# A change to a kernel

A Trainium2 kernel in raw Bass. Each change is traced through the code before it is run; then its result is given, and at the end why.

## The inputs

From the reference program:

~~~python
kernel_name = 'mk_conv_preact_d4_conv_nchw512_r2_b0df36'
~~~

The reference program's inputs, by name, type and shape:

~~~text
x: float32 [2, 256, 32, 32]
L0_conv_dw_w: float32 [256, 1, 3, 3]
L0_conv_dw_b: float32 [256]
L0_conv_ln_g: float32 [256]
L0_conv_ln_b: float32 [256]
L0_conv_off_w: float32 [256, 288]
L0_conv_off_b: float32 [288]
L0_conv_mask_w: float32 [256, 144]
L0_conv_mask_b: float32 [144]
L0_conv_in_w: float32 [256, 256]
L0_conv_in_b: float32 [256]
L0_conv_out_w: float32 [256, 256]
L0_conv_out_b: float32 [256]
L1_conv_w_pw1: float32 [512, 256]
L1_conv_w_pw2: float32 [256, 512]
L1_conv_star_scale: float32 [1]
L1_conv_star_bias: float32 [1]
L1_conv_rw_fc1_w: float32 [128, 256, 1, 1]
L1_conv_rw_fc1_b: float32 [128]
L1_conv_rw_conv_w: float32 [128, 128, 1, 1]
L1_conv_rw_conv_b: float32 [128]
L1_conv_rw_fc2_w: float32 [2048, 128, 1, 1]
L1_conv_rw_fc2_b: float32 [2048]
L1_conv_sp_fc1_w: float32 [128, 256, 3, 3]
L1_conv_sp_fc1_b: float32 [128]
L1_conv_sp_fc2_w: float32 [2048, 128, 3, 3]
L1_conv_sp_fc2_b: float32 [2048]
L1_conv_complex_weights: float32 [32, 17, 4, 2]
L1_conv_spatial_weights: float32 [32, 32, 4]
L2_conv_w_qkv: float32 [768, 256]
L2_conv_w_dw: float32 [768, 1, 5, 5]
L2_conv_w_pw: float32 [768, 8, 1, 1]
L2_conv_w_proj: float32 [256, 512]
L2_conv_bn_gamma: float32 [256]
L2_conv_bn_beta: float32 [256]
L2_conv_bn_mean: float32 [256]
L2_conv_bn_var: float32 [256]
L3_conv_dw_w: float32 [256, 1, 3, 3]
L3_conv_dw_b: float32 [256]
L3_conv_bn1_g: float32 [256]
L3_conv_bn1_b: float32 [256]
L3_conv_bn1_m: float32 [256]
L3_conv_bn1_v: float32 [256]
L3_conv_pw_w: float32 [256, 256, 1, 1]
L3_conv_pw_b: float32 [256]
L3_conv_bn2_g: float32 [256]
L3_conv_bn2_b: float32 [256]
L3_conv_bn2_m: float32 [256]
L3_conv_bn2_v: float32 [256]
~~~

## The kernel

This version passes the check below. Parts that the changes do not touch are left out, as marked.

~~~python
from contextlib import ExitStack
import numpy as np
import concourse.bass as bass
from concourse import mybir
F32 = mybir.dt.float32
I32 = mybir.dt.int32
BF16 = mybir.dt.bfloat16
ALU = mybir.AluOpType
ACT = mybir.ActivationFunctionType
AX = mybir.AxisListType
B, C, H, W = 2, 256, 32, 32
PIX = H * W
P = 128
HALVES = C // P
COLS = B * PIX
# ... lines 16 to 18 left out
CHUNKS = COLS // BANK
G, K2 = 16, 9
XX = W // 2
NOM = 3 * G * K2
GH = G // HALVES
CG = C // G
XG = XX * GH
NPT = K2 * XG
ND = 5
# ... lines 28 to 52 left out
DW_ACC = {(0, 0): 4, (1, 0): 0, (1, 1): 2}
# ... lines 54 to 56 left out
PSUM_WEIGHTS = 16
POOL_IN_FIRST_HALF = (19, 21, 24)
# ... lines 59 to 62 left out
        self.engine, self.sem, self.n = engine, sem, 0
    def add(self, ins):
        ins.then_inc(self.sem, 1)
        self.n += 1
        return self.n
# ... lines 68 to 72 left out
def channel_columns():
    names, at = {}, 0
    for name, width in (("dw0_w", 18), ("dw0_b", 2), ("ln_g", 2), ("ln_b", 2), ("out_b", 2),
# ... lines 76 to 78 left out
        names[name] = (at, at + width)
        at += width
    return names, at
def mixer_kernel(nc, x_in, out, w, xpad_dram, general_dram):
    cv_at, cv_n = channel_columns()
    with ExitStack() as ctx:
# ... lines 85 to 88 left out
        psum = ctx.enter_context(nc.psum_tensor("psum", [P, 8, BANK], F32))
        def words(at, n):
            assert at + n <= arena_words, (at, n)
            return arena[:, at:at + n]
# ... lines 93 to 96 left out
        X = take(HALVES * COLS).rearrange("p (h b q) -> p h b q", h=HALVES, b=B)
        Z = take(HALVES * B * HP * HP).rearrange("p (i y x) -> p i y x", y=HP, x=HP)
        z_base = HALVES * COLS
# ... lines 100 to 126 left out
        s_gn_sd, s_gn_coef, s_z = sem("gn_sd"), sem("gn_coef"), sem("z_padded_written")
        s_zc = sem("z_unpadded_written")
        s_zb = sem("z_border_zero")
        s_x_new = sem("x_updated")
        s_dve, s_pool = sem("dve_steps"), sem("pool_steps")
        s_out = sem("output_stored")
        o = L
        inw = words(o, 512).rearrange("p (k c) -> p k c", k=2); o += 512
        omw = words(o, 2 * NOM).rearrange("p (k c) -> p k c", k=2); o += 2 * NOM
        outw = words(o, 512).rearrange("p (k c) -> p k c", k=2); o += 512
        inb = words(o, C); o += C
        omb = words(o, NOM); o += NOM
        XSc = words(o, (XX + 4) * C).rearrange("p (x c) -> p x c", c=C); o += (XX + 4) * C
        XSd = words(o, 4 * (XX + 4) * P).rearrange("p (d x c) -> p d x c", d=4, c=P); o += 4 * (XX + 4) * P
        r1 = o; o += 2 * HALVES * COLS
        Zc = words(o, HALVES * COLS).rearrange("p (i q) -> p i q", q=PIX)
        OM = words(o, XX * NOM).rearrange("p (x o) -> p x o", o=NOM); o += XX * NOM
        mask = words(o, 2 * NPT).rearrange("p (h k g) -> p h k g", h=2, k=K2); o += 2 * NPT
# ... lines 145 to 151 stand in the diff
        dw_tmp = [words(wd_at + PIX * j, PIX) for j in range(3)]
        tap0 = words(wd_at + 3 * PIX, 9 * P).rearrange("p (a m) -> p a m", a=9)
        s_taps, s_dwt, s_dwb = sem("dw_tap_matrices"), sem("dw_by_tensor"), sem("dw_bias_added")
        s_dwp, s_dwa = sem("dw_tap_products"), sem("dw_tap_products_added")
        g1cm = words(r1, HALVES * COLS).rearrange("p (h x q) -> p h x q", h=HALVES, x=XX)
        hats = words(r1, 6 * NPT).rearrange("p (a k g) -> p a k g", a=6, k=K2)
        wk = [words(r1 + 6 * NPT, NPT), mask[:, 0].rearrange("p k g -> p (k g)")]
# ... lines 159 to 170 stand in the diff
        s_shz = sem("shift_border_zero")
        s_x1 = sem("x1_ready")
        s_lnv, s_lnsd = sem("ln_var"), sem("ln_sd")
        s_x1t, s_x1n = sem("x1_turned"), sem("x1_normalised")
        s_back, s_g1 = sem("x1n_turned_back"), sem("gelu_done")
        s_om, s_ome = sem("offset_mask_ready"), sem("offset_mask_evacuated")
        s_lgs, s_exp = sem("mask_logits_shifted"), sem("mask_exp")
        s_amax = sem("offset_amax")
        s_habs, s_mask, s_general = sem("hat_values"), sem("mask_ready"), sem("general_path_done")
        s_hat = [sem(f"hats_ready_{hf}") for hf in range(2)]
        s_wd = [sem(f"displacement_weights_{hf}") for hf in range(2)]
        s_pd, s_pp = sem("product_by_dve"), sem("product_by_pool")
        s_acc = sem("product_accumulated")
        s_outT, s_op, s_halo = sem("sampled_evacuated"), sem("out_projected"), sem("halo_columns")
        s_gen, s_gstep = sem("general_dma"), sem("general_step")
        o = L
        fc1w = words(o, 2 * P).rearrange("p (k c) -> p k c", k=2); o += 2 * P
        convw = words(o, P); o += P
# ... lines 189 to 204 left out
        sr_act = words(o, COLS); o += COLS
        Zc1 = words(o, HALVES * COLS).rearrange("p (i q) -> p i q", q=PIX)
# ... lines 207 to 237 left out
        ya = [words(z_base + 512 * j, 512) for j in range(2)]
        yb = [words(z_base + 1024 + 512 * j, 512) for j in range(2)]
        y_w = [words(z_base + 2048 + 512 * j, 512) for j in range(2)]
        spec = [at.rearrange("p (a c) -> p a c", a=2) for at in
                (words(z_base + 3072, 1024), words(z_base + 4096, 1024), sr_act[:, 0:1024], sr_act[:, 1024:2048],
# ... lines 243 to 245 left out
        Zc2 = words(z_base, HALVES * COLS).rearrange("p (i q) -> p i q", q=PIX)
        spare_tmp = words(z_base + HALVES * COLS, 1024)
        rden = words(z_base + HALVES * COLS, BANK)
        qkvw = words(o, 2 * 768).rearrange("p (k c) -> p k c", k=2)
        num_s = [words(at, BANK) for at in (o, o + BANK)]; o += 1536
        num_s1 = num_s + [words(z_base + BANK * j, BANK) for j in range(6)]
        pwm = words(o, QKV_TILES * HALF).rearrange("p (t m) -> p t m", t=QKV_TILES); o += QKV_TILES * HALF
        EARLY_MATRICES, LATE_MATRIX = [0, 2, 4, 1, 5], 3
        pwt_at = {LATE_MATRIX: z_base + 3 * PIX}
# ... lines 255 to 267 left out
        flat = [words(o + COLS * t, COLS) for t in range(QKV_TILES)]; o += QKV_TILES * COLS
        tile_pad = B * QROW * QROW
        local = [words(o, COLS), flat[0], words(o + COLS, COLS), flat[1], words(o + 2 * COLS, COLS),
                 words(padq_at, COLS)]; o += 3 * COLS
        att = [flat[2], flat[3], words(padq_at + 2 * tile_pad, COLS), words(padq_at + 3 * tile_pad, COLS)]
# ... lines 273 to 303 left out
        early_tmp = [local[2][:, 0:PIX], local[2][:, PIX:COLS], spare_tmp]
# ... lines 305 to 312 left out
        def filter_tap(eng, t, b, a):
            wt = col("dw2_w", t * K5 + a)
            if a == TENSOR_TAPS[t]:
                return eng.tensor_scalar(filter_acc, tap_view(t, a, b), wt, None, ALU.mult)
# ... lines 317 to 319 left out
            return eng.scalar_tensor_tensor(dst, tap_view(t, a, b), wt, filter_acc, ALU.mult, ALU.add)
# ... lines 321 to 323 left out
        h3 = words(o, HALVES * COLS).rearrange("p (i q) -> p i q", q=PIX); o += HALVES * COLS
        o3 = words(o, HALVES * COLS).rearrange("p (i q) -> p i q", q=PIX); o += HALVES * COLS
        pk = small[:, 424:440].rearrange("p (a i) -> p a i", a=4)
        tap3_tmp = [words(o + 1024 * j, 1024) for j in range(2)]; o += 2048
        s_w3, s_dw3, s_h3 = sem("l3_weights_loaded"), sem("l3_dw_by_dve"), sem("l3_hidden")
        L0_PRODUCTS = 9
        s_kept, s_pw3, s_o3 = sem("l3_pruned"), sem("l3_pointwise"), sem("l3_result")
        acc3 = psum[:, 6:8, :].rearrange("p t (y x) -> p (t y) x", x=W)
        def tap3_view(i, tap):
            dy, dx = divmod(tap, 3)
            return Z[:, i, PAD - 1 + dy:PAD - 1 + dy + H, PAD - 1 + dx:PAD - 1 + dx + W]
        def filter3(eng, i, tap):
            dst = h3[:, i, :].rearrange("p (y x) -> p y x", y=H)
            wt = col("dw3_w", i // 2 * 9 + tap)
            if tap == 0:
                return eng.tensor_scalar(acc3, tap3_view(i, tap), wt, None, ALU.mult)
            if i == 3:
                return eng.scalar_tensor_tensor(dst, tap3_view(i, tap), wt, dst, ALU.mult, ALU.add)
            return eng.scalar_tensor_tensor(dst if tap == 8 else acc3, tap3_view(i, tap), wt, acc3, ALU.mult, ALU.add)
        ORDER = [2, 1, 3, 0, 4]
# ... lines 344 to 365 stand in the diff
            src = XSc[:, i:i + XX, hf * P:(hf + 1) * P] if j == 2 else XSd[:, j - (j > 2), i:i + XX, :]
# ... lines 367 to 385 stand in the diff
            dy, dx = divmod(tap, 3)
            return Z[:, 2 * k + b, PAD - 1 + dy:PAD - 1 + dy + H, PAD - 1 + dx:PAD - 1 + dx + W]
        def dw_sum(k, b):
            at = DW_ACC[k, b]
            return psum[:, at:at + 2, :].rearrange("p t (y x) -> p (t y) x", x=W)
        gen_x, gen_y, gen_hy, gen_w = (words(wd_at + NPT * j, NPT).rearrange("p (k g) -> p k g", k=K2) for j in range(4))
        gen_src, gen_acc = prods[0], prods[1]
        gen_tmp = gen_src[:, 0:NPT].rearrange("p (k g) -> p k g", k=K2)
        gen_dy, gen_dx = small[:, 440:441], small[:, 441:442]
        def restart(pool):
            pool.dma_reset(range(s_gen.num, s_gen.num + 1))
            pool.sem_clear(s_gen)
        def hat(me, g, out_, at, centre):
            me.link(g.tensor_scalar(out_, at, centre, None, ALU.subtract))
            me.link(g.tensor_scalar(gen_tmp, out_, 0.0, None, ALU.max))
            me.link(g.tensor_scalar(out_, out_, 0.0, None, ALU.min))
            me.link(g.tensor_tensor(out_, out_, gen_tmp, ALU.subtract))
            me.link(g.tensor_scalar(out_, out_, 1.0, 0.0, ALU.add, ALU.max))
        def general_path(pool, g, any_beyond):
            with pool.If(any_beyond > 0):
# ... lines 406 to 408 left out
                blank = xpad_dram.rearrange("b y x c -> (b y x c)").rearrange("(n p q) -> n p q", p=P, q=XX * P)
                for n in range(blank.shape[0]):
                    g.dma_start(blank[n], gen_acc).then_inc(s_gen, 16)
                    pool.wait_ge(s_gen, 16 * (n + 1))
                for b in range(B):
                    for s_ in range(2):
                        rows = XSc[b * 64 + s_:(b + 1) * 64:2, PAD:PAD + XX, :]
                        g.dma_start(xpad_dram[b, REACH:REACH + H, REACH + XX * s_:REACH + XX * (s_ + 1), :], rows).then_inc(s_gen, 16)
                        pool.wait_ge(s_gen, 16 * (blank.shape[0] + 1 + 2 * b + s_))
                restart(pool)
                pool.sem_clear(s_gstep)
                offs = OM[:, :, 0:2 * G * K2].rearrange("p x (h g k a) -> p h a k x g", h=2, g=GH, k=K2)
                for hf in range(HALVES):
                    me = Steps(pool, s_gstep)
                    for k in range(K2):
                        for a_, dst in ((0, gen_x), (1, gen_y)):
                            shift = float((k // 3, k % 3)[a_] - 1)
                            me.add(g.tensor_scalar(dst[:, k].rearrange("p (x g) -> p x g", g=GH), offs[:, hf, a_, k], shift, None, ALU.add))
# ... lines 427 to 429 left out
                    with pool.Fori(0, 2 * REACH) as i:
# ... lines 431 to 436 left out
                        with pool.Fori(0, 2 * REACH) as j:
# ... lines 438 to 443 left out
                            for b in range(B):
                                for s_ in range(2):
                                    src = xpad_dram[b, bass.ds(i, H), bass.ds(j + XX * s_, XX), hf * P:(hf + 1) * P]
# ... lines 447 to 449 left out
                            weight = gen_w[:, 0].rearrange("p (x g) -> p x g", g=GH).unsqueeze(3).to_broadcast([P, XX, GH, CG])
                            term = gen_src.rearrange("p (x g c) -> p x g c", g=GH, c=CG)
                            me.link(g.tensor_tensor(term, term, weight, ALU.mult))
# ... lines 453 to 458 left out
        def add_general(pool, g, any_beyond, n):
            with pool.If(any_beyond > 0):
                g.dma_start(prods[n % NB], general_dram[plan[n][0]], accum_op=ALU.add).then_inc(s_gen, 16)
# ... lines 462 to 465 left out
        def _(sp):
# ... lines 467 to 472 left out
            sp.dma_start(head_mask, w["head_mask"]).then_inc(s_const, 16)
            sp.dma_start(small[:, 96:103], w["small_consts"]).then_inc(s_const, 16)
            sp.dma_start(inw, w["in_w"].rearrange("(k p) c -> p k c", p=P)).then_inc(s_w0, 16)
            sp.dma_start(inb, w["in_b"].partition_broadcast(P)).then_inc(s_w0, 16)
            sp.dma_start(omw[:, :, 0:2 * G * K2], w["off_w"].rearrange("(k p) c -> p k c", p=P)).then_inc(s_w0, 16)
            sp.dma_start(omw[:, :, 2 * G * K2:], w["mask_w"].rearrange("(k p) c -> p k c", p=P)).then_inc(s_w0, 16)
            sp.dma_start(omb[:, 0:2 * G * K2], w["off_b"].partition_broadcast(P)).then_inc(s_w0, 16)
            sp.dma_start(omb[:, 2 * G * K2:], w["mask_b"].partition_broadcast(P)).then_inc(s_w0, 16)
            sp.dma_start(outw, w["out_w"].rearrange("(k p) c -> p k c", p=P)).then_inc(s_w0, 16)
            sp.wait_ge(s_xpe, 8)
            sp.wait_ge(s_shz, 2)
            sp.dma_start(XSc[1::2, 0:PAD], XSc[0::2, XX:XX + PAD]).then_inc(s_halo, 16)
            sp.dma_start(XSc[0::2, PAD + XX:], XSc[1::2, PAD:2 * PAD]).then_inc(s_halo, 16)
            sp.wait_ge(s_halo, 32)
            for hf in range(HALVES):
                for a, j in enumerate(ORDER[1:]):
                    if hf:
                        sp.wait_ge(s_acc, ND * (a + 2))
# ... lines 491 to 497 stand in the diff
            sp.dma_start(convw, w["conv_w"]).then_inc(s_w1, 16)
            sp.dma_start(dft, w["dft"]).then_inc(s_w1, 16)
            sp.dma_start(craw, w["spectra"]).then_inc(s_craw, 16)
            sp.dma_start(ccoef, w["spectra_coef"]).then_inc(s_craw, 16)
            sp.dma_start(sp1w, w["sp1_w"].rearrange("(k p) t c -> p k t c", p=P)).then_inc(s_w1b, 16)
            sp.dma_start(spw, w["spatial_w"]).then_inc(s_w1b, 16)
            sp.dma_start(fc2b.rearrange("p f n -> p (f n)"), w["fc2_b"]).then_inc(s_w1b, 16)
            sp.dma_start(pw2w, w["pw2_w"].rearrange("(k p) c -> p k c", p=P)).then_inc(s_w1b, 16)
            for c in range(3):
                sp.dma_start(chunk_at[c], w["fc2_w"][c]).then_inc(s_str[c], 16)
            for b in range(B):
                for t in range(WT):
                    sp.wait_ge(s_f1e, WT * b + t + 1)
                    sp.dma_start(w["bounce"][0, b, :, t, :], U[b][:, t, :]).then_inc(s_uo[b], 16)
            for b in range(B):
                sp.wait_ge(s_uo[b], 16 * WT)
                if b == 0:
# ... lines 515 to 538 left out
            for n, i in enumerate((0, 2, 1, 3)):
# ... lines 540 to 544 left out
        def _(pe):
# ... lines 546 to 561 left out
            for n in range(8):
# ... lines 563 to 566 left out
                for u in range(2):
                    for k in range(HALVES):
                        lhs = Zc[:, 2 * k:2 * k + 2, :].rearrange("p b q -> p (b q)")[:, 2 * n + u::XX]
# ... lines 570 to 572 left out
            for t in range(8):
# ... lines 574 to 577 left out
                for u in range(2):
                    for k in range(HALVES):
                        m = pe.transpose(psum[:, t, u * C + k * P:u * C + (k + 1) * P],
                                         x1cm[:, k, 2 * t + u::XX], ident)
                m.then_inc(s_x1t, 1)
            for t in range(8):
                q, k = divmod(t, 2)
                pe.wait_ge(s_x1n, 4 * (q + 1))
                for u in range(4):
                    m = pe.transpose(psum[:, t, u * P:(u + 1) * P], x1n[:, 4 * q + u, k * P:(k + 1) * P], ident)
                m.then_inc(s_back, 1)
            for t in range(XX):
                pe.wait_ge(s_g1, max(2 * (t // 4 + 1), t % 8 + 1))
                if t >= 8:
                    pe.wait_ge(s_ome, t - 7)
                for k in range(HALVES):
                    m = pe.matmul(psum[:, t % 8, 0:NOM], g1cm[:, k, t, :], omw[:, k], start=(k == 0), stop=(k == 1))
                m.then_inc(s_om, 1)
            pe.wait_ge(s_ome, XX)
            opened = set()
            for n in range(9):
                ky, kx = divmod(n, 3)
# ... lines 600 to 606 stand in the diff
                m.then_inc(s_wka, 1)
            pe.wait_ge(s_wd[0], 1)
            for n, (hf, j, i) in enumerate(plan):
                first, last = n % (ND * ND) == 0, n % (ND * ND) == ND * ND - 1
                if by_pool[n]:
                    pe.wait_ge(s_pp, upto_pool[n])
                else:
                    pe.wait_ge(s_pd, upto_dve[n])
                for xx in range(XX):
                    m = pe.matmul(psum[:, 4 * hf + xx // 4, xx % 4 * P:(xx % 4 + 1) * P], prods[n % NB][:, xx * P:(xx + 1) * P],
                                  ident, start=(first and xx % 4 == 0), stop=last, is_transpose=True, skip_group_check=True)
                m.then_inc(s_acc, 1)
            pe.wait_ge(s_outT, 8)
            for t in range(8):
                mh, q = divmod(t, 4)
                for k in range(HALVES):
                    m = pe.matmul(psum[:, t, :], outw[:, k, mh * P:(mh + 1) * P],
                                  outT[:, k, 4 * q:4 * q + 4, :], start=(k == 0), stop=(k == 1))
# ... lines 625 to 629 left out
            for c in range(CHUNKS):
                for k in range(HALVES):
# ... lines 632 to 636 left out
            for i in range(TILES + 3):
                if i < TILES:
# ... lines 639 to 643 left out
                    for k in range(HALVES):
# ... lines 645 to 664 left out
            for c in range(CHUNKS):
                b, yh = divmod(c, 2)
                for k in range(HALVES):
# ... lines 668 to 732 left out
            for i in range(TILES + 1):
                if 2 <= i < TILES:
                    spatial_weight(i)
                if i >= 1:
# ... lines 737 to 751 left out
                    if n % 4 == 3:
                        pe.wait_ge(s_o1e, n + 1)
                        pe.wait_ge(s_i2e, TILES)
                        for mh in range(HALVES):
# ... lines 756 to 766 left out
            for i in range(QKV_TILES * CHUNKS):
# ... lines 768 to 771 left out
                for k in range(HALVES):
# ... lines 773 to 807 left out
            def numerator(src, queries, s_):
# ... lines 809 to 812 left out
                elif src == 0:
# ... lines 814 to 818 left out
            def spread(src, s_):
# ... lines 820 to 825 left out
                elif src:
# ... lines 827 to 829 left out
            def local_set(i):
                n = next(n for n in range(len(Y_UNITS)) if i < sets_before[n + 1])
                (t, b), tap = Y_UNITS[n], i - sets_before[n]
                if tap == 0:
                    pe.wait_ge(s_pwm, (EARLY_MATRICES + [LATE_MATRIX]).index(t) + 1)
                    if n >= 2:
                        pe.wait_ge(s_yqe, n - 1)
                    elif n == 1:
# ... lines 838 to 845 left out
            def local_rest(n):
# ... lines 847 to 849 left out
                else:
                    pe.wait_ge(s_dwd, 2 * DVE_TILES.index(t) + b + 1)
# ... lines 852 to 885 left out
            def project(c, ks):
                for mh in range(HALVES):
# ... lines 888 to 919 left out
            for b in range(B):
                pe.wait_ge(s_kept, 2 * (b + 1))
                for mh in range(HALVES):
                    for c in range(2):
                        for k in range(HALVES):
# ... lines 925 to 928 left out
        def _(dve):
# ... lines 930 to 983 left out
            def evacuate_xproj(n):
                dve.wait_ge(s_xp, n + 1)
                v.tensor_tensor(XSc[:, PAD + 2 * n:PAD + 2 * n + 2, :], psum[:, XPROJ_BANKS[n % 4], :].rearrange("p (x c) -> p x c", c=C),
                                inb.unsqueeze(1).to_broadcast([P, 2, C]), ALU.add).then_inc(s_xpe, 1)
            after_first = 0
            for k, b in DW_ORDER:
                for tap in range(PE_TAPS.get((k, b), 0), 9):
                    if (k, b) != DW_ORDER[0] and tap == PE_TAPS[k, b]:
                        dve.wait_ge(s_dwb, b + 1)
                    elif tap:
# ... lines 994 to 1014 left out
            for t in range(XX):
# ... lines 1016 to 1018 left out
            for t in range(XX):
# ... lines 1020 to 1026 left out
            for t in range(XX):
                v.tensor_scalar(x1n[:, t, :], tiles[:, t, :], ln_rs[:, t:t + 1], ln_nb[:, t:t + 1],
                                ALU.mult, ALU.add).then_inc(s_x1n, 1)
            logits = OM[:, :, 2 * G * K2:].rearrange("p x (h g k) -> p h x g k", h=2, k=K2)
            for part in range(2):
                xs = slice(8 * part, 8 * part + 8)
                for t in range(8 * part, 8 * part + 8):
                    dve.wait_ge(s_om, t + 1)
                    v.tensor_tensor(OM[:, t, :], psum[:, t % 8, 0:NOM], omb, ALU.add).then_inc(s_ome, 1)
                dve.wait_ge(s_ome, 8 * (part + 1))
                me.add(v.tensor_reduce(amax_part[:, part:part + 1], OM[:, xs, 0:2 * G * K2], AX.XY, ALU.max, apply_absolute_value=True))
                for hf in range(2):
                    n = me.add(v.tensor_reduce(sm_t[:, hf].rearrange("p (x g) -> p x g", g=GH)[:, xs], logits[:, hf, xs], AX.X, ALU.max))
# ... lines 1040 to 1042 left out
                for hf in range(2):
                    v.tensor_tensor(mask_x[:, hf, :, xs], logits[:, hf, xs].rearrange("p x g k -> p k x g"),
                                    sm_t[:, hf].rearrange("p (x g) -> p x g", g=GH)[:, xs].unsqueeze(1).to_broadcast([P, K2, 8, GH]),
                                    ALU.subtract).then_inc(s_lgs, 1)
            for hf in range(2):
# ... lines 1048 to 1050 left out
                v.tensor_tensor(mask[:, hf], mask[:, hf], sm_t[:, hf].unsqueeze(1).to_broadcast([P, K2, XG]), ALU.mult).then_inc(s_mask, 1)
# ... lines 1052 to 1054 left out
            for ky in range(3):
                n = me.add(v.scalar_tensor_tensor(hats[:, 3 + ky], hats[:, 3 + ky], within, mask[:, 0], ALU.mult, ALU.mult))
            me.upto(n)
            for n in range(9):
                ky, kx = divmod(n, 3)
                if n >= 2:
                    dve.wait_ge(s_wka, n - 1)
                v.tensor_tensor(wk[n % 2], hats[:, 3 + ky].rearrange("p k g -> p (k g)"),
                                hats[:, kx].rearrange("p k g -> p (k g)"), ALU.mult).then_inc(s_wk, 1)
            dve.wait_ge(s_wka, 9)
            for n in range(len(plan)):
                if not by_pool[n]:
                    await_product_inputs(dve, n)
                    product(v, n).then_inc(s_pd, 1)
            for t in range(8):
# ... lines 1070 to 1074 left out
                xv = X[:, mh].rearrange("p b (r x) -> p x (b r)", x=XX)[:, 4 * q:4 * q + 4, :]
# ... lines 1076 to 1097 left out
            for c in range(CHUNKS):
# ... lines 1099 to 1101 left out
                for dx, (lo, hi) in enumerate(span):
                    n = me.add(v.tensor_reduce(rsums[:, dx, b, rows], hidden[:, b, rows, lo:hi], AX.X, ALU.add))
            me.upto(n)
            for dy, (lo, hi) in enumerate(span):
                n = me.add(v.tensor_reduce(means[:, 1 + 3 * dy:4 + 3 * dy, 2:4], rsums[:, :, :, lo:hi], AX.X, ALU.add))
# ... lines 1107 to 1114 left out
            v.tensor_tensor(logits1, logits1, lg_max.unsqueeze(1).to_broadcast([P, NF, 16]), ALU.subtract).then_inc(s_rl, 1)
# ... lines 1116 to 1118 left out
            me.link(v.tensor_tensor(logits1, logits1, lg_rec.unsqueeze(1).to_broadcast([P, NF, 16]), ALU.mult))
# ... lines 1120 to 1123 left out
            for g_, j in enumerate(ROUTE_PART):
# ... lines 1125 to 1137 left out
            def update_x1(m):
                b, q = divmod(m, 2)
                for mh in range(HALVES):
# ... lines 1141 to 1155 left out
            def mask_products(src):
                for b in range(B):
                    dve.wait_ge(s_vk, src * TILES + WT * (b + 1) if src else TILES)
                    v.tensor_tensor(vkm[:, src, b], vk_sum(src, b).rearrange("p (g m) -> p g m", g=2),
                                    head_mask.unsqueeze(1).to_broadcast([P, 2, P]), ALU.mult).then_inc(s_vkm, 1)
# ... lines 1161 to 1175 left out
            for t in DVE_TILES:
                for b in range(B):
                    dve.wait_ge(s_qp, CHUNKS * Q_ORDER.index(t) + 2 * (b + 1))
                    for tap in range(TENSOR_TAPS[t], K5):
                        if tap > TENSOR_TAPS[t]:
                            me.upto(tap_n)
                        elif (t, b) != (DVE_TILES[0], 0):
                            dve.wait_ge(s_dwd, 2 * DVE_TILES.index(t) + b)
# ... lines 1184 to 1202 left out
            for j in range(5):
# ... lines 1204 to 1210 left out
                if j >= 1:
                    b, q = divmod(j - 1, 2)
                    for mh in range(HALVES):
# ... lines 1214 to 1221 left out
            def keep_flags(a_, i, data, thresh):
                me.link(v.tensor_reduce(pk[:, 2 * a_, i:i + 1], data, AX.X, ALU.max))
                me.link(v.tensor_scalar(pk[:, 2 * a_ + 1, i:i + 1], pk[:, 2 * a_, i:i + 1], thresh, None, ALU.is_ge))
                return pk[:, 2 * a_ + 1, i:i + 1]
            def keep_hidden(a_, i):
                dve.wait_ge(s_h3, a_ + 1)
                keep = keep_flags(0, i, h3[:, i, :], DW_THRESH)
                v.tensor_scalar(h3[:, i, :], h3[:, i, :], keep, None, ALU.mult).then_inc(s_kept, 1)
            for i in (0, 1):
                for tap in range(9):
                    if tap:
                        me.upto(tap_n)
                    elif i:
# ... lines 1235 to 1248 left out
            for a_, i in enumerate((0, 2, 1, 3)):
                dve.wait_ge(s_o3, a_ + 1)
# ... lines 1251 to 1254 left out
        def _(act):
# ... lines 1256 to 1279 left out
            for tap in range(max(PE_TAPS.values())):
                ins = a.activation(tap0[:, tap, :], ident, ACT.Copy, scale=col("dw0_w", 9 + tap))
# ... lines 1282 to 1285 left out
            def tap_product(tap):
# ... lines 1287 to 1291 left out
                else:
                    ins = a.activation(dst, tap_image(0, 1, tap), ACT.Copy, scale=col("dw0_w", tap))
                ins.then_inc(s_dwp, 1)
            def add_bias(n):
                act.wait_ge(s_dwt, n + 1)
                at = psum[:, 2 * n:2 * n + 2, :].rearrange("p t q -> p (t q)")
                a.activation(at, at, ACT.Identity, bias=col("dw0_b", 1)).then_inc(s_dwb, 1)
# ... lines 1299 to 1321 left out
            def exponentials(part):
                for hf in range(2):
                    act.wait_ge(s_lgs, 2 * part + hf + 1)
                    at = mask_x[:, hf, :, 8 * part:8 * part + 8]
                    a.activation(at, at, ACT.Exp).then_inc(s_exp, 1)
            offs = OM[:, :, 0:2 * G * K2].rearrange("p x (h g k a) -> p h a k x g", h=2, g=GH, k=K2)
            def hat_values(dst, at):
                at_dst = [dst[:, k].rearrange("p k (x g) -> p k x g", g=GH) for k in range(3)]
                a.activation(at_dst[1], at, ACT.Abs)
                a.activation(at_dst[0], at, ACT.Relu, scale=-1.0)
                a.activation(at_dst[2], at, ACT.Relu).then_inc(s_habs, 1)
            exponentials(0)
            act.wait_ge(s_om, XX)
            act.wait_ge(s_ome, XX)
            hat_values(hats[:, 0:3], offs[:, 0, 0])
            exponentials(1)
            hat_values(hats[:, 3:6], offs[:, 0, 1])
            for ax in range(2):
                act.wait_ge(s_habs, ax + 1)
                ins = a.activation(hats[:, 3 * ax + 1], hats[:, 3 * ax + 1], ACT.Identity, scale=-1.0, bias=hat_shift[:, 0:1])
            ins.then_inc(s_hat[0], 1)
            act.wait_ge(s_general, 1)
            offs1_x = wk1.rearrange("p (k x g) -> p k x g", k=K2, g=GH)
            a.activation(offs1_x, offs[:, 1, 0], ACT.Copy).then_inc(s_habs, 1)
            hat_values(hats1_y, offs[:, 1, 1])
            act.wait_ge(s_habs, 4)
            act.wait_ge(s_lgs, 4)
            act.wait_ge(s_amax, 1)
            hat_values(hats1_x, offs1_x)
            for ax, h_ in enumerate((hats1_y, hats1_x)):
                act.wait_ge(s_habs, ax + 4)
                ins = a.activation(h_[:, 1], h_[:, 1], ACT.Identity, scale=-1.0, bias=hat_shift[:, 0:1])
# ... lines 1354 to 1369 stand in the diff
                a.activation(sr_act[:, c * BANK:(c + 1) * BANK], psum[:, c, :], ACT.Relu, bias=col("fc1_b")).then_inc(s_fc1r, 1)
            for c in range(CHUNKS):
                act.wait_ge(s_cv, c + 1)
                a.activation(sr_act[:, c * BANK:(c + 1) * BANK], psum[:, 4 + c, :], ACT.Relu, bias=col("conv_b"),
                             accum_out=racc[:, c:c + 1]).then_inc(s_cvr, 1)
            for i in range(TILES + 4):
                if i < TILES:
                    act.wait_ge(s_pw1, i + 1)
                    a.activation(xp[:, i, :], psum[:, i % 4, :], ACT.Relu).then_inc(s_pw1r, 1)
                if i >= 4:
                    n = i - 4
                    b, t = divmod(n, WT)
                    act.wait_ge(s_f1, n + 1)
                    if n == 0:
                        act.wait_ge(s_cwe, 1)
                    a.activation(U[b][:, t, :], psum[:, 4 + n % 4, :], ACT.Copy).then_inc(s_f1e, 1)
            for c in range(CHUNKS):
                act.wait_ge(s_sp, c + 1)
# ... lines 1388 to 1390 left out
            def copy_spectrum(i):
# ... lines 1392 to 1395 left out
                elif i == 2:
                    act.wait_ge(s_u, 1)
                a.activation(spec[i % NS], psum[:, 2 * (i % 2):2 * (i % 2) + 2, :], ACT.Copy).then_inc(s_f2e, 1)
# ... lines 1399 to 1401 left out
            a.activation(lg_rows, psum[:, 4, :], ACT.Copy).then_inc(s_lgc, 1)
# ... lines 1403 to 1408 left out
            a.activation(route[:, 0:2, :], psum[0:PARTS * NF, 4:6, :], ACT.Copy).then_inc(s_rtc, 1)
            for i in range(TILES + 2):
                if i + NS < TILES:
                    copy_spectrum(i + NS)
                if i >= 2:
# ... lines 1414 to 1419 left out
                    a.activation(U[b][:, t, :], psum[:, 6 + n % 2, :], ACT.Copy).then_inc(s_i2e, 1)
            for n in range(TILES):
# ... lines 1422 to 1425 left out
                a.activation(OT[b][:, :, t, :], psum[:, 2 + n % 2, :].rearrange("p (k j) -> p k j", k=KM), ACT.Copy).then_inc(s_o1e, 1)
            group_norm(2, Zc2)
            made = [0]
            def tap_products(count):
                for n in range(made[0], min(count, len(pool_taps))):
                    t, tap, b = pool_taps[n]
                    act.wait_ge(s_qp, CHUNKS * (Q_ORDER.index(t) + 1))
                    if n >= 3:
                        act.wait_ge(s_ta, n - 2)
                    a.activation(tap_tmp(n).rearrange("p (y x) -> p y x", y=H), tap_view(t, tap, b), ACT.Copy,
# ... lines 1436 to 1438 left out
            for i in range(QKV_TILES * CHUNKS):
# ... lines 1440 to 1442 left out
                a.activation(padq[:, t, b, 2 + 16 * yh:18 + 16 * yh, 2:2 + W], psum[:, i % 4, :].rearrange("p (y x) -> p y x", y=16),
                             ACT.Copy).then_inc(s_qp, 1)
                dst = flat[t][:, c * BANK:(c + 1) * BANK]
                if t in (1, 3):
                    a.activation(dst, psum[:, i % 4, :], ACT.Copy).then_inc(s_qf, 1)
                elif t in (0, 2):
# ... lines 1449 to 1453 left out
            def copy_turned(src, made):
                for i in range(TILES):
# ... lines 1456 to 1459 left out
                    a.activation(turned[n % 2], psum[:, 4 + n % 2, :], ACT.Copy).then_inc(s_trc, 1)
                    if src == 0:
                        tap_products(made + i)
            def copy_numerators(src, which=range(8)):
                for s_ in which:
# ... lines 1465 to 1468 left out
                    a.activation((num_s1[s_] if src else num_s[s_ % 2]), psum[:, num_bank(n), :], ACT.Copy).then_inc(s_ns, 1)
            def copy_local(n):
                t, b = Y_UNITS[n]
                act.wait_ge(s_yq, n + 1)
                for c, half, to in QUARTERS:
                    bank = psum[y_rows(to), y_banks(n)[half], :]
                    rows, q = y_rows(half), 2 * b + c
                    dst = local[t][rows, q * BANK:(q + 1) * BANK]
                    if t in (1, 3):
                        ins = a.activation(dst, bank, ACT.Copy)
                    elif t in (0, 2):
                        ins = a.activation(dst, bank, ACT.Relu, accum_out=kacc[rows, 1, t // 2, q:q + 1])
                    else:
                        ins = a.activation(dst, bank, ACT.Relu)
                ins.then_inc(s_yqe, 1)
            copy_turned(0, 15)
            for s_ in range(8):
                copy_numerators(0, [s_])
                if s_ in UNITS_DUE:
                    copy_local(UNITS_DUE.index(s_))
# ... lines 1489 to 1503 left out
            for tap in range(9):
                ins = a.activation(tap3[:, tap, :], ident, ACT.Copy, scale=col("dw3_w", 9 + tap))
# ... lines 1506 to 1518 left out
            for tap in range(POOL_TAPS3):
                if tap >= 2:
                    act.wait_ge(s_dwa, L0_PRODUCTS + tap - 1)
                a.activation(tap3_tmp[tap % 2].rearrange("p (y x) -> p y x", y=H), tap3_view(3, tap),
                             ACT.Copy, scale=col("dw3_w", 9 + tap)).then_inc(s_dwp, 1)
# ... lines 1524 to 1527 left out
            for n, i in enumerate((0, 2, 1, 3)):
                h, b = divmod(i, 2)
                act.wait_ge(s_pw3, n + 1)
                bank = (2 + 4 * b + 2 * h) % 8
                a.activation(o3[:, i, :].rearrange("p (c q) -> p c q", c=2), psum[:, bank:bank + 2, :], ACT.Relu,
                             scale=bn_inv[:, 4 + h:5 + h], bias=bn_off[:, 4 + h:5 + h]).then_inc(s_o3, 1)
        @block.gpsimd
        def _(pool):
# ... lines 1536 to 1543 left out
            g.memset(XSc[:, 0:PAD], 0.0)
            g.memset(XSc[:, PAD + XX:], 0.0).then_inc(s_shz, 1)
            g.memset(XSd, 0.0).then_inc(s_shz, 1)
            for tap in range(9):
                pool.wait_ge(s_dwp, tap + 1)
                dst = x1cm[:, 0, PIX:2 * PIX]
                if tap == 0:
                    g.tensor_copy(dst, dw_tmp[0]).then_inc(s_dwa, 1)
                else:
                    pool.wait_ge(s_dwa, tap)
                    g.tensor_tensor(dst, dst, dw_tmp[tap % 3], ALU.add).then_inc(s_dwa, 1)
            pool.wait_ge(s_amax, 1)
            me.link(g.partition_all_reduce(amax_all, amax, P, bass.bass_isa.ReduceOp.max))
            me.add(g.tensor_scalar(within, amax_all, 1.0, None, ALU.is_le))
            me.link(g.tensor_scalar(beyond, amax_all, 1.0, None, ALU.is_gt))
            any_beyond = pool.value_load(beyond[0:1, 0:1], min_val=0, max_val=1)
            general_path(pool, g, any_beyond)
            g.memset(small[:, 442:443], 0.0).then_inc(s_general, 1)
# ... lines 1562 to 1575 stand in the diff
                    else:
                        me.link(ins)
            for n in range(len(plan)):
                if by_pool[n]:
                    await_product_inputs(pool, n)
                    if n in last_of_half:
                        me.link(product(g, n))
                        add_general(pool, g, any_beyond, n)
                        g.memset(small[:, 443:444], 0.0).then_inc(s_pp, 1)
                    else:
                        product(g, n).then_inc(s_pp, 1)
            pool.wait_ge(s_acc, len(plan))
            pool.wait_ge(s_mask, 2)
            zero_border().then_inc(s_zb, 1)
            pool.wait_ge(s_craw, 32)
            n = me.add(g.tensor_tensor(cwe[:, 0], craw[:, 0], craw[:, 1], ALU.add))
            me.add(g.tensor_tensor(craw[:, 2], craw[:, 2], ccoef[:, 0], ALU.mult))
            me.link(g.tensor_tensor(craw[:, 3], craw[:, 3], ccoef[:, 1], ALU.mult))
# ... lines 1594 to 1612 left out
            for half in range(2):
                rows = y_rows(half)
                me.link(g.tensor_tensor(pwm[rows], pwm[rows], head_mask[rows, HALF * half:HALF * half + HALF].unsqueeze(1).to_broadcast([HALF, QKV_TILES, HALF]), ALU.mult))
            def tap_matrices(t):
                taps = TENSOR_TAPS[t]
                return g.tensor_tensor(pwt[t], pwm[:, t, :].unsqueeze(1).to_broadcast([P, taps, HALF]),
                                       col("dw2_w", t * K5, taps).unsqueeze(2).to_broadcast([P, taps, HALF]), ALU.mult)
            def denominator_weights(src):
                me.link(g.tensor_tensor(ksum[:, src], kacc[:, src, :, 0:4:2], kacc[:, src, :, 1:4:2], ALU.add))
                for gr in range(2):
                    ins = g.tensor_tensor(denw[:, src, :, gr, 16 * gr:16 * gr + 16], head_cols[:, 0:16].unsqueeze(1).to_broadcast([P, B, 16]),
                                          ksum[:, src, gr, :].unsqueeze(2).to_broadcast([P, B, 16]), ALU.mult)
# ... lines 1625 to 1629 left out
            for n, (t, tap, b) in enumerate(pool_taps):
                if tap == TENSOR_TAPS[t] and t == 5:
                    pool.wait_ge(s_yq, 2)
                if n == WEIGH_AT:
                    pool.wait_ge(s_qf, CHUNKS * (Q_ORDER.index(2) + 1))
# ... lines 1635 to 1638 left out
                if n == WEIGH_LOCAL_AT:
                    pool.wait_ge(s_yqe, Y_UNITS.index((2, 1)) + 1)
# ... lines 1641 to 1657 left out
def host_arrays(**i):
    at, n = channel_columns()
    cv = np.zeros((P, n), np.float32)
    def put(name, a):
        a = np.asarray(a, np.float32).reshape(-1, P, *np.shape(a)[1:]).reshape(-1, P, int(np.prod(np.shape(a)[1:]) or 1))
        lo, hi = at[name]
        cv[:, lo:hi] = a.transpose(1, 0, 2).reshape(P, hi - lo)
# ... lines 1665 to 1693 left out
    first, second, sign = spectra_maps()
    cw = i["L1_conv_complex_weights"].transpose(2, 3, 0, 1)
    r["spectra"] = np.stack([cw[:, part, m[:, 0], m[:, 1]] for part in (0, 1) for m in (first, second)], 1)
# ... lines 1697 to 1720 left out
def dft_rows():
    rows = []
    for t in range(WT):
        if t == 0:
            for ky in (0, H // 2):
                rows += [(ky, kx, 0) for kx in range(17)] + [(ky, kx, 1) for kx in range(1, 16)]
        for ky in ([1] if t == 0 else [2 * t, 2 * t + 1]):
            rows += [(ky, kx, part) for part in (0, 1) for kx in range(W)]
    return rows
def dft_constants():
# ... lines 1731 to 1734 left out
    for t in range(WT):
        for j, (ky, part) in enumerate(comps[t]):
            for y in range(H):
                ang = 2 * np.pi * ky * y / H
# ... lines 1739 to 1743 left out
    for a, t in enumerate((0, 1)):
        for m in range(P):
            ky, kx, part = rows[t * P + m]
            for j, (cy, cpart) in enumerate(comps[t]):
                if cy != ky:
                    continue
                for x in range(W):
                    q = 8 * (4 * j + x // 8) + x % 8
                    e = np.exp(-2j * np.pi * kx * x / W) / np.sqrt(W) * (1j if cpart else 1)
# ... lines 1753 to 1757 left out
def spectra_maps():
    first, second, sign = [], [], np.zeros((2, 1024), np.float32)
    for n, (ky, kx, part) in enumerate(dft_rows()):
        if kx in (0, W // 2):
            first.append((ky, kx)); second.append((-ky % H, kx)); sign[:, n] = 0.5, -0.5
        elif kx < W // 2:
            first.append((ky, kx)); second.append((ky, kx)); sign[:, n] = 0.5, 0.5
        else:
            first.append((-ky % H, W - kx)); second.append(first[-1]); sign[:, n] = -0.5, -0.5
    return np.array(first), np.array(second), sign
def kernel(**inputs):
# ... lines 1769 to 1774 left out
    aps = {k[:-5]: nc.dram_tensor(k, a.shape, mybir.dt.from_np(a.dtype), kind="ExternalInput").ap() for k, a in arrays.items()}
    out = nc.dram_tensor("out_dram", (B, C, PIX), F32, kind="ExternalOutput").ap()
    pad_image = nc.dram_tensor("xproj_padded", (B, PADDED, PADDED, C), F32).ap()
    general = nc.dram_tensor("general_sample", (HALVES, P, XX * P), F32).ap()
# ... lines 1779 to 1782 left out
~~~

## The check

Each version is built for the chip and then run in the instruction-level simulator with its race detector on. The run must end, and the outputs must be finite and agree with the reference within bounds. A version can fail by a data race, a semaphore race, a deadlock, NaN or inf, wrong values, a read of memory that it has not written, or a refusal by the build. The simulator fills memory that was never written with NaN and refuses most reads of bytes that still belong to an earlier tile.

## Change 1, to the kernel above

~~~diff
--- before.py
+++ after.py
@@ -145,7 +145,7 @@
         mask_x = mask.rearrange("p h k (x g) -> p h k x g", g=GH)
         amax_part = small[:, 444:446]
         wd_at = o
-        Wd = words(o, ND * ND * XG).rearrange("p (i j g) -> p i j g", i=ND, j=ND); o += ND * ND * XG
+        o += ND * ND * XG
         hats1_y = words(o, 3 * NPT).rearrange("p (a k g) -> p a k g", a=3, k=K2); o += 3 * NPT
         x1cm = words(r1, HALVES * COLS).rearrange("p (h q) -> p h q", h=HALVES)
         x1n = words(r1 + HALVES * COLS, HALVES * COLS).rearrange("p (x c) -> p x c", c=C)
@@ -159,12 +159,13 @@
         s_wk, s_wka = sem("weight_terms"), sem("weight_terms_added")
         wk1 = words(L, NPT)
         hats1_x = OM.rearrange("p x o -> p (x o)")[:, XX * NOM - 3 * NPT:].rearrange("p (a k g) -> p a k g", a=3, k=K2)
-        prods = [words(at, COLS) for at in (z_base, z_base + COLS, r1 + HALVES * COLS, r1 + (HALVES + 1) * COLS)]
+        prods = [words(at, COLS) for at in (z_base, z_base + COLS, r1 + HALVES * COLS, r1 + (HALVES + 1) * COLS,
+                                            wd_at + 9 * XG)]
         NB = len(prods)
         sm_t = words(z_base + 4096, 2 * XG).rearrange("p (h g) -> p h g", h=2)
         sm_r = words(z_base + 4096 + 2 * XG, 2 * XG).rearrange("p (h g) -> p h g", h=2)
         first_rest = words(wd_at, 9 * XG).rearrange("p (d g) -> p d g", d=9)
-        Wds = [None, OM.rearrange("p x o -> p (x o)")[:, 0:ND * ND * XG].rearrange("p (i j g) -> p i j g", i=ND, j=ND)]
+        Wd1 = OM.rearrange("p x o -> p (x o)")[:, 0:ND * ND * XG].rearrange("p (i j g) -> p i j g", i=ND, j=ND)
         outT = words(r1, HALVES * COLS).rearrange("p (h x q) -> p h x q", h=HALVES, x=XX)
         s_xp, s_xpe = sem("xproj_ready"), sem("xproj_evacuated")
         s_shift = [sem(f"xproj_shifted_{j}") for j in range(4)]
@@ -344,22 +345,24 @@
         plan = []
         for hf in range(HALVES):
             for j in ORDER:
-                for i in (range(ND), (0, 3, 1, 4, 2))[hf]:
+                for i in (range(ND), (3, 0, 4, 1, 2) if j == ORDER[0] else (0, 3, 1, 4, 2))[hf]:
                     plan.append((hf, j, i))
         last = plan.index((1, ORDER[-1], 4))
         plan[last], plan[-1] = plan[-1], plan[last]
         last_of_half = [len(plan) // 2 - 1, len(plan) - 1]
-        slots = [{(i, j): n for n, (hf, j, i) in enumerate(plan[:len(plan) // 2])},
-                 {(i, j): i * ND + j for i in range(ND) for j in range(ND)}]
-        by_pool = [n in POOL_IN_FIRST_HALF or (hf == 1 and slots[1][i, j] >= PSUM_WEIGHTS) for n, (hf, j, i) in enumerate(plan)]
+        slots = {(i, j): n for n, (hf, j, i) in enumerate(plan[:len(plan) // 2])}
+        second = {(i, j): 3 * a + i for a, j in enumerate(ORDER) for i in range(3)}
+        second[3, ORDER[3]] = 15
+        by_pool = [n in POOL_IN_FIRST_HALF or (hf == 1 and (i, j) not in second) for n, (hf, j, i) in enumerate(plan)]
         def first_weight_at(slot):
             return divmod(slot + 16 if slot < PSUM_WEIGHTS else slot - PSUM_WEIGHTS, 4)
-        def weight_of(hf, j, i):
-            slot = slots[hf][i, j]
-            if slot < PSUM_WEIGHTS:
-                bank, at = (4, 0)[hf] + slot // 4, slot % 4
-                return psum[:, bank, at * XG:(at + 1) * XG]
-            return first_rest[:, slot - PSUM_WEIGHTS, :] if hf == 0 else Wds[1][:, i, j, :]
+        def weight_of(n):
+            hf, j, i = plan[n]
+            if by_pool[n]:
+                return Wd1[:, i, j, :] if hf else first_rest[:, n - PSUM_WEIGHTS, :]
+            slot = second[i, j] if hf else n % PSUM_WEIGHTS
+            bank, at = (4, 0)[hf] + slot // 4, slot % 4
+            return psum[:, bank, at * XG:(at + 1) * XG]
         upto_dve = np.cumsum([not b for b in by_pool]).tolist()
         upto_pool = np.cumsum(by_pool).tolist()
         def shifted(hf, j, i):
@@ -367,19 +370,21 @@
             return src.rearrange("p x (g c) -> p x g c", c=CG)
         def product(eng, n):
             hf, j, i = plan[n]
-            weight = weight_of(hf, j, i).rearrange("p (x g) -> p x g", g=GH).unsqueeze(3).to_broadcast([P, XX, GH, CG])
+            weight = weight_of(n).rearrange("p (x g) -> p x g", g=GH).unsqueeze(3).to_broadcast([P, XX, GH, CG])
             return eng.tensor_tensor(prods[n % NB].rearrange("p (x g c) -> p x g c", g=GH, c=CG),
                                      shifted(hf, j, i), weight, ALU.mult)
         def await_product_inputs(eng, n):
             hf, j, i = plan[n]
-            if slots[hf][i, j] >= PSUM_WEIGHTS:
+            if by_pool[n]:
                 eng.wait_ge(s_wd[hf], 1)
             elif hf:
-                eng.wait_ge(s_wd[1], 2)
+                eng.wait_ge(s_wd[1], second[i, j] // 4 + 2)
+            elif n >= PSUM_WEIGHTS:
+                eng.wait_ge(s_wd[0], n // 4 - 2)
             if j == 2:
                 eng.wait_ge(s_halo, 32)
             else:
-                eng.wait_ge(s_shift[j - (j > 2)], 32 * (hf + 1))
+                eng.wait_ge(s_shift[j - (j > 2)], 64 * (hf + 1))
             if n >= NB:
                 eng.wait_ge(s_acc, n - NB + 1)
         def tap_image(k, b, tap):
@@ -491,7 +496,8 @@
                     d = 2 * (j - 2)
                     for b in range(B):
                         lo, hi = b * 64 + max(0, -d), b * 64 + 64 - max(0, d)
-                        sp.dma_start(XSd[lo:hi, j - (j > 2)], XSc[lo + d:hi + d, :, hf * P:(hf + 1) * P]).then_inc(s_shift[j - (j > 2)], 16)
+                        for lo, hi in ((lo, lo + 48), (lo + 48, hi)):
+                            sp.dma_start(XSd[lo:hi, j - (j > 2)], XSc[lo + d:hi + d, :, hf * P:(hf + 1) * P]).then_inc(s_shift[j - (j > 2)], 16)
             sp.wait_ge(s_x_new, 8)
             for dst, name in ((fc1w, "fc1_w"), (pw1w, "pw1_w")):
                 sp.dma_start(dst, w[name].rearrange("(k p) c -> p k c", p=P)).then_inc(s_w1, 16)
@@ -600,7 +606,7 @@
                 pe.wait_ge(s_wk, n + 1)
                 for i in range(3):
                     for j in range(3):
-                        bank, at = first_weight_at(slots[0][kx + i, ky + j])
+                        bank, at = first_weight_at(slots[kx + i, ky + j])
                         m = pe.matmul(psum[:, bank, at * XG:(at + 1) * XG], ident, wk[n % 2][:, (3 * i + j) * XG:(3 * i + j + 1) * XG],
                                       start=(bank not in opened), stop=(n == 8), skip_group_check=True)
                         opened.add(bank)
@@ -1354,16 +1360,36 @@
             ins.then_inc(s_hat[1], 1)
             act.wait_ge(s_wka, 9)
             a.activation(first_rest.rearrange("p d g -> p (d g)"), psum[:, 0:3, :].rearrange("p t q -> p (t q)")[:, 0:9 * XG], ACT.Copy).then_inc(s_wd[0], 1)
-            for hf in range(2):
-                act.wait_ge(s_acc, ND * ND * (hf + 1))
-                for q in range(4):
-                    a.activation(outT[:, hf, 4 * q:4 * q + 4, :], psum[:, 4 * hf + q, :].rearrange("p (x q) -> p x q", x=4),
-                                 ACT.Copy).then_inc(s_outT, 1)
-                if hf == 0:
-                    act.wait_ge(s_wd[1], 1)
-                    act.wait_ge(s_outT, 4)
-                    a.activation(psum[:, 0:4, :].rearrange("p t q -> p (t q)"),
-                                 Wds[1].rearrange("p i j g -> p (i j g)")[:, 0:COLS], ACT.Copy).then_inc(s_wd[1], 1)
+            act.wait_ge(s_wd[0], 1)
+            for q in range(2):
+                act.wait_ge(s_pd, 4 * (q + 1))
+                a.activation(psum[:, 4 + q, :], first_rest[:, 4 * q:4 * q + 4, :].rearrange("p d g -> p (d g)"), ACT.Copy).then_inc(s_wd[0], 1)
+            def copy_sampled(hf, q):
+                a.activation(outT[:, hf, 4 * q:4 * q + 4, :], psum[:, 4 * hf + q, :].rearrange("p (x q) -> p x q", x=4),
+                             ACT.Copy).then_inc(s_outT, 1)
+            def second_weights(slot, i, n, j):
+                return a.activation(psum[:, slot // 4, slot % 4 * XG:(slot % 4 + n) * XG].rearrange("p (s g) -> p s g", g=XG),
+                                    Wd1[:, i:i + n, j, :], ACT.Copy)
+            j0, j1, j2, j3, j4 = ORDER
+            act.wait_ge(s_acc, ND * ND)
+            act.wait_ge(s_wd[1], 1)
+            for q in range(4):
+                copy_sampled(0, q)
+            act.wait_ge(s_outT, 1)
+            second_weights(0, 0, 3, j0)
+            second_weights(3, 0, 1, j1).then_inc(s_wd[1], 1)
+            act.wait_ge(s_outT, 2)
+            second_weights(4, 1, 2, j1)
+            second_weights(6, 0, 2, j2).then_inc(s_wd[1], 1)
+            act.wait_ge(s_outT, 3)
+            second_weights(8, 2, 1, j2)
+            second_weights(9, 0, 3, j3).then_inc(s_wd[1], 1)
+            act.wait_ge(s_outT, 4)
+            second_weights(12, 0, 3, j4)
+            second_weights(15, 3, 1, j3).then_inc(s_wd[1], 1)
+            act.wait_ge(s_acc, 2 * ND * ND)
+            for q in range(4):
+                copy_sampled(1, q)
             group_norm(1, Zc1)
             for c in range(CHUNKS):
                 act.wait_ge(s_fc1, c + 1)
@@ -1562,14 +1588,14 @@
             pool.wait_ge(s_mask, 2)
             me.link(g.tensor_scalar(mask[:, 1], mask[:, 1], within, None, ALU.mult))
             pool.wait_ge(s_hat[1], 1)
-            me.add(g.memset(Wds[1], 0.0))
+            me.add(g.memset(Wd1, 0.0))
             for ky in range(3):
                 me.link(g.tensor_tensor(hats1_y[:, ky], hats1_y[:, ky], mask[:, 1], ALU.mult))
             for ky in range(3):
                 for kx in range(3):
                     me.link(g.tensor_tensor(wk1, hats1_y[:, ky].rearrange("p k g -> p (k g)"),
                                             hats1_x[:, kx].rearrange("p k g -> p (k g)"), ALU.mult))
-                    window = Wds[1][:, kx:kx + 3, ky:ky + 3, :]
+                    window = Wd1[:, kx:kx + 3, ky:ky + 3, :]
                     ins = g.tensor_tensor(window, window, wk1.rearrange("p (i j g) -> p i j g", i=3, j=3), ALU.add)
                     if ky == 2 and kx == 2:
                         ins.then_inc(s_wd[1], 1)
~~~

### Trace

1. The hunks, in order.
 - Hunk 1: the name `Wd` goes; the 3200 words at `wd_at` stay reserved.
 - Hunk 2: `prods` gains a fifth buffer at `wd_at + 9 * XG`, so NB goes from 4 to 5; `Wds[1]` is renamed `Wd1`.
 - Hunk 3: second-half plan order for j=2, single `slots`, new `second`, `by_pool`, `weight_of(n)`.
 - Hunk 4: `product` and the waits on `s_wd`, `s_acc` and `s_shift` (64 per half).
 - Hunk 5: each shift DMA is cut in two.
 - Hunk 6: `slots[kx + i, ky + j]` on TensorE.
 - Hunk 7: ScalarE copies leftover first-half weights to banks 4 and 5, and second-half weights to banks 0 to 3 bank by bank, with new increments.
 - Hunk 8: `Wd1` in Pool code.

2. Space of the fifth buffer. XG=128, so it starts at wd_at+1152 and has 2048 words, ending at wd_at+3200. `first_rest` holds 0..1151 and `hats1_y` starts at 3200. It touches neither, and the arena does not grow.

3. Who held those words before? `dw_tmp` covers 0..3071, `tap0` 3072..4223, `gen_x` to `gen_w` 0..4607. The first writer is product n=4 on VectorE, with no `s_acc` wait since n<NB. Pool's `dw_tmp` reads precede its computation of `within`, which VectorE multiplies into the hats; TensorE's `tap0` reads precede its offset matmuls and `s_wka`, and `dve.wait_ge(s_wka, 9)` stands before the products. The general path also uses `prods[0]` and `prods[1]` as `gen_src` and `gen_acc`, which products 0 and 1 write earlier on the same VectorE stream. Its ordering sits in left-out lines near 1052. Product 4 comes behind the same waits, so no new exposure is visible.

4. Reuse of the ring. Product n waits for `s_acc` ≥ n-4. n=5 waits 1 (transpose 0 read prods[0]); n=19 on Pool waits 15 (transpose 14 read prods[4]); n=49 waits 45 (transpose 44 read prods[4]). TensorE increments in order. The general add uses `prods[n % NB]` for n=24 and 49, both prods[4], the buffer just produced and linked.

5. The plan. ORDER is [2,1,3,0,4]. Second half: j=2 gives i = 3,0,4,1,2 at n=25..29; j=4 gives 0,3,1,4,2 at 45..49. `last` is 48, and the swap puts (1,4,4) at 49. Is 49 a Pool product, as `last_of_half` needs? (4,4) is not in `second`, so yes. n=24 is in the Pool tuple.

6. `second` gives slots 3a+i for i in 0..2, that is 0..14, and (3,0) gets 15. Sixteen VectorE products, nine Pool products. Pool reads `Wd1` in SBUF or `first_rest` indices 3, 5, 8; it never reads PSUM.

7. First-half weights. TensorE accumulates slot n<16 in banks 4..7 and the rest in banks 0..2. ScalarE copies 9*XG from banks 0..2 to `first_rest`, then increments `s_wd[0]` to 1; TensorE waits for 1 before transposing into banks 0..3. Next, `act.wait_ge(s_pd, 4)` releases bank 4: products 0..3, all VectorE, have read it. `s_pd` 8 does so for bank 5. No Pool product comes below 19, so the counts map straight to n.

8. Does VectorE read the new copy in time? n=16 uses slot 0, bank 4, and waits 16//4-2=2, which is after q=0. n=20 uses slot 4, bank 5, and waits 3. n=23 waits 3. n=24 would need 4, but it is Pool's and waits 1. At those times ScalarE writes bank 4 while VectorE reads 5 or later, or writes 5 while VectorE reads 6 or later (or 4 at n=16, another bank). TensorE is in 0..3. Bank collision finds no pair, even under the PSUM rule of the Trainium skill that reads against reads count.

9. Could ScalarE's wait for `s_pd` 4 and 8 lock? Products 0..7 need halo, shifts and `s_acc` up to 3; from ScalarE, TensorE needs only `s_wd[0]` ≥ 1, already given. No cycle.

10. Second-half weights, checked by slot. `(0,0,3,j0)` fills 0..2; `(3,0,1,j1)` is second[0,1]=3. `(4,1,2,j1)` fills 4,5; `(6,0,2,j2)` fills 6,7. `(8,2,1,j2)` fills 8; `(9,0,3,j3)` fills 9..11. `(12,0,3,j4)` fills 12..14; `(15,3,1,j3)` is (3,0)=15. None crosses a bank: slot%4+n never exceeds 4. Shapes are [P,n,128] on both sides, fp32 into PSUM.

11. Waits for them. Pool's increment makes `s_wd[1]` 1, and ScalarE waits for 1 before its own 2..5, so no increment can stand in for another. VectorE waits slot//4+2. n=26, slot 0, waits 2; (3,0) at n=41, slot 15, waits 5; n=48, slot 14, waits 5. The increment rides on the second write of each bank; the ScalarE queue is strict FIFO and the earlier write finishes with it, as `hat_values` also relies on. VectorE thus reads a bank only after ScalarE has left it.

12. Is bank q emptied before overwriting? `s_acc` 25 ends the first-half transposes into 0..3; `s_outT` ≥ q+1 shows the copy out of bank q finished. `s_outT` totals 8, which TensorE waits for.

13. TensorE on banks 4..7 from n=25. It has waited for every first-half VectorE product through n=23, so all reads of 4..7 are over, and the copies to 4 and 5 precede products 16 and 20. Afterwards VectorE and ScalarE stay in 0..3 until `s_acc` 50.

14. Does moving `act.wait_ge(s_wd[1], 1)` ahead of the outT copies lock? Pool makes `Wd1` before its product loop and needs `s_hat[1]`, issued earlier by ScalarE. Product 25 on Pool waits `s_acc` 21, reachable without ScalarE's outT copies. Closed.

15. Shift DMAs. j=0, b=0: lo=4, hi=64 gives 4..52 and 52..64. j=4: 0..48 and 48..60. The tuple is built before lo and hi are rebound, so the second piece uses the original hi. Four DMAs of 16 make 64; the second half makes 128, issued after `s_acc` ≥ ND*(a+2), which implies the first 64 were consumed. Sources sit at lo+d, inside each image.

16. `slots` on TensorE is the old `slots[0]`. `Wd1` is memset before the window adds, as the old name was. No printed use of a removed name remains.

17. Weighing. The riskiest new access is product 4 into words that `dw_tmp` and the general path once held; `dve.wait_ge(s_wka, 9)` and the waits shared with product 0 cover it. Next are the ScalarE writes to banks 4 and 5, closed by `act.wait_ge(s_pd, 4 * (q + 1))`. No fault was found, so the version is expected to pass.

Verdict before the run: it passes the check (chance of passing: 88 in 100).

### Result

The version passed the check.

## Why change 1 passed

A near version failed with a data race:

~~~text
PsumBankConflict: PSUM bank conflict (core 0): Activation WRITE(psum) and the earlier DVE READ(psum) both use PSUM bank 0, partitions 0-31, and nothing orders them: the earlier instruction is DVE instruction #189 and engine Activation is only synchronized with DVE instructions through #186.
Prior Instruction I-3487 : DVE TensorTensor wait:S[product_accumulated]>=25 out=[dt.float32@arena_set+46899:[[53000, 128], [1, 2048]]] in=[dt.float32@arena_set+13619:[[53000, 128], [256, 16], [1, 128]], dt.float32@psum_set+256:[[4096, 128], [1, 128], [0, 16]]] op=AluOpType.mult  update:S[product_by_dve]++1
[cut]
~~~

From that version to this one:

~~~diff
--- before.py
+++ after.py
@@ -379,5 +379,5 @@
                 eng.wait_ge(s_wd[hf], 1)
             elif hf:
-                eng.wait_ge(s_wd[1], 7 if (i, j) == (3, ORDER[3]) else ORDER.index(j) + 2)
+                eng.wait_ge(s_wd[1], second[i, j] // 4 + 2)
             elif n >= PSUM_WEIGHTS:
                 eng.wait_ge(s_wd[0], n // 4 - 2)
@@ -1368,17 +1368,24 @@
                 a.activation(outT[:, hf, 4 * q:4 * q + 4, :], psum[:, 4 * hf + q, :].rearrange("p (x q) -> p x q", x=4),
                              ACT.Copy).then_inc(s_outT, 1)
-            def second_weights(slot, weights):
-                a.activation(psum[:, 0:4, :].rearrange("p t (s g) -> p (t s) g", g=XG)[:, slot:slot + weights.shape[1], :],
-                             weights, ACT.Copy).then_inc(s_wd[1], 1)
+            def second_weights(slot, i, n, j):
+                return a.activation(psum[:, slot // 4, slot % 4 * XG:(slot % 4 + n) * XG].rearrange("p (s g) -> p s g", g=XG),
+                                    Wd1[:, i:i + n, j, :], ACT.Copy)
+            j0, j1, j2, j3, j4 = ORDER
             act.wait_ge(s_acc, ND * ND)
             act.wait_ge(s_wd[1], 1)
-            copied = 0
-            for a_, j in enumerate(ORDER):
-                while copied * 4 <= min(3 * a_ + 2, 15):
-                    copy_sampled(0, copied)
-                    copied += 1
-                act.wait_ge(s_outT, copied)
-                second_weights(3 * a_, Wd1[:, 0:3, j, :])
-            second_weights(15, Wd1[:, 3, ORDER[3]:ORDER[3] + 1, :])
+            for q in range(4):
+                copy_sampled(0, q)
+            act.wait_ge(s_outT, 1)
+            second_weights(0, 0, 3, j0)
+            second_weights(3, 0, 1, j1).then_inc(s_wd[1], 1)
+            act.wait_ge(s_outT, 2)
+            second_weights(4, 1, 2, j1)
+            second_weights(6, 0, 2, j2).then_inc(s_wd[1], 1)
+            act.wait_ge(s_outT, 3)
+            second_weights(8, 2, 1, j2)
+            second_weights(9, 0, 3, j3).then_inc(s_wd[1], 1)
+            act.wait_ge(s_outT, 4)
+            second_weights(12, 0, 3, j4)
+            second_weights(15, 3, 1, j3).then_inc(s_wd[1], 1)
             act.wait_ge(s_acc, 2 * ND * ND)
             for q in range(4):
~~~

The easiest place to break is the second half, where ScalarE refills banks 0 to 3 while VectorE already reads weights from them. A bank is safe only if nothing in it remains to be written when it is released, unless that later write waits for the reads. `second_weights(0, 0, 3, j0)` carries no increment; `second_weights(3, 0, 1, j1).then_inc(s_wd[1], 1)` carries it after the last slot of bank 0. `eng.wait_ge(s_wd[1], second[i, j] // 4 + 2)` then holds VectorE by bank, not by column j.

The near version released by j. After slots 0 to 2 it raised `s_wd[1]` to 2, and a j=2 product waited only for `ORDER.index(j) + 2` = 2. The message's read starts at word 256, which is slot 2 of bank 0; its wait on `product_accumulated` for 25 makes it n=29, (i, j) = (2, 2). The Activation write is cut from the message. Likely it is the next copy, slots 3 to 5, whose first slot lies in bank 0.

The deciding rule is in the message and in the Trainium skill's PSUM page: two engines on one bank and quadrant must be ordered, even at different columns. In this version no ScalarE refill write to bank 0 follows that release.

On a chip. No chip run of this version is shown, and a pass in the simulator leaves that open.

The trace in hindsight. The forecast was right. Steps 10 and 11 decided it: no copy crosses a bank, and "The increment rides on the second write of each bank". Slots 0 to 3 fill bank 0 before `s_wd[1]` reaches 2, and the waits recount as 2 at n=26, 5 at n=41 and 5 at n=48. Step 12 closes the other side, the emptying of each bank. Step 3 rested on left-out lines for the order between the general path and the products; step 11 rested on ScalarE finishing its earlier write with the later one. The pass settles both for the checker only, and the first only if the arm under `pool.If(any_beyond > 0)` ran. Step 17 ranked the `dw_tmp` overlap as riskiest, while the near version failed in the bank refill that step 11 had closed.

To carry over. When a change releases PSUM weights piece by piece to another engine, check that each increment comes after the last write to that bank, unless the later write waits for the reads, and that each reader's wait covers the bank of its slot and not just the logical group.
